# A change to a kernel

A Trainium2 kernel in raw Bass. Each change is traced through the code before it is run; then its result is given, and at the end why.

## The inputs

From the reference program:

~~~python
kernel_name = 'mk_early_fusion_d1_tok_img768_r4_188ae3'
~~~

The reference program's inputs, by name, type and shape:

~~~text
x: float32 [8, 3, 112, 112]
txt: float32 [8, 128, 192]
L0_tok_W: float32 [768, 192]
L0_tok_b: float32 [192]
L0_tok_positions: float32 [1, 192, 14, 14]
L0_tok_cls_embedding: float32 [1, 1, 192]
L0_attn_e: float32 [2, 512, 192]
L0_attn_p: float32 [2, 512, 192]
L0_attn_ln_w: float32 [192]
L0_attn_W_qk: float32 [12, 192]
L0_attn_W_o: float32 [192, 2304]
L0_attn_wte: float32 [50257, 192]
L0_ffn_gate_w: float32 [192, 16]
L0_ffn_gate_b: float32 [16]
L0_ffn_bias: float32 [16]
L0_ffn_Wu: float32 [16, 192, 128]
L0_ffn_bu: float32 [16, 128]
L0_ffn_Wg: float32 [16, 192, 128]
L0_ffn_bg: float32 [16, 128]
L0_ffn_Wd: float32 [16, 128, 192]
L0_ffn_bd: float32 [16, 192]
L0_ffn_sWu: float32 [192, 128]
L0_ffn_sbu: float32 [128]
L0_ffn_sWg: float32 [192, 128]
L0_ffn_sbg: float32 [128]
L0_ffn_sWd: float32 [128, 192]
L0_ffn_sbd: float32 [192]
~~~

## The kernel

This version passes the check below. Parts that the changes do not touch are left out, as marked.

~~~python
import math
from contextlib import ExitStack
import numpy as np
import concourse.bass as bass
from concourse import mybir
F32 = mybir.dt.float32
F32R = mybir.dt.float32r
BF16 = mybir.dt.bfloat16
ALU = mybir.AluOpType
ACT = mybir.ActivationFunctionType
AX = mybir.AxisListType
P = 128
EPS = 1e-5
MASKED = -1e30
NEVER = -3e38
class Tally:
    def __init__(self, sem):
        self.sem, self.base, self.n = sem, 0, 0
    @property
    def at(self):
        return self.base + self.n
    def mark(self, ins):
        ins.then_inc(self.sem, 1)
        self.n += 1
def early_fusion_kernel(nc, x, txt, tok_W, tok_b, tok_pos, ln_w, W_qk, W_o, wte,
                        gate_w, gate_b, bias, experts, bdown, rows, out):
# ... lines 27 to 33 stand in the diff
    TAIL = S - P
    NH = W_qk.shape[1] // 2
    EB = E - P
    V = wte.shape[0]
    NW, _, WX = experts.shape
    NE = NW - 1
    HID = P
    GRP = 4
    UPB = NH // GRP
    UPP = 2 * UPB
    SP = P + 64
    CW = 2 * S
    TT = 2 * TAIL
# ... lines 47 to 53 left out
    assert TAIL <= 64 and EB == 64 and WX == 4 * HID + E + 2 and WROWS == WR * NCHUNK and NH == GRP * UPB
    assert PAIRS == 4 and KX == 6 and NPOS <= 64
    NT = 3 * PAIRS
# ... lines 57 to 59 left out
    GROUP = [[(sum(ROWS_OF[GT * g:GT * g + j]), ROWS_OF[GT * g + j]) for j in range(GT)] for g in range(NG)]
    WIDE = [sum(n for _, n in tiles) for tiles in GROUP]
    GW = max(WIDE)
# ... lines 63 to 66 left out
    WAH0 = 6
    EARLY = 4
    HELD = 3
    WSUM = 81
    RING = 4
    STEPS = NW
# ... lines 73 to 75 left out
    with ExitStack() as ctx:
# ... lines 77 to 80 left out
        bank = [ctx.enter_context(nc.psum_tensor(f"bank{n}", [P, 512], F32)) for n in range(8)]
# ... lines 82 to 92 left out
        sign = sb("sign", [P, 1])
# ... lines 94 to 97 left out
        with ExitStack() as plain:
            area_a, area_b, area_o, area_w, area_k, area_t, area_e, area_p = [plain.enter_context(nc.sbuf_tensor(n, [P, c], F32)) for n, c in sizes]
# ... lines 100 to 122 left out
        hin = sb("hin", [P, B, 2, E])
        htail = sb("htail", [P, PAIRS, E])
# ... lines 125 to 142 left out
        pT1 = sb("pT1", [P, GRP, TAIL])
        oT = part_of(area_o, 0, P, NCH, CW)
        ximg = area_o[:, 0:PAIRS * KX * P].rearrange("p (i k t) -> p i k t", i=PAIRS, k=KX)
# ... lines 146 to 149 left out
        xf = hin[:].rearrange("p b c e -> p (b c e)").rearrange("p (t e) -> p t e", t=NT)
# ... lines 151 to 168 left out
        def projected(i, t):
            if t == 2:
                return bank[5][0:TT, 0:E]
            return bank[7][:, 0:E] if t == 0 and i < PAIRS - 1 else bank[4][:, t * E:(t + 1) * E]
        def expert_at(e, plain):
# ... lines 174 to 176 left out
            else:
                region, at = o, 2 * HID * (NW - WAH0) + (e - LATE) * WX
# ... lines 179 to 181 left out
        wah_early = sb("wah_early", [P, WAH0, 2, HID], F32R)
        wah_late = part_of(round_o, 0, P, NW - WAH0, 2, HID)
        def wah(e):
            return wah_early[:, e] if e < WAH0 else wah_late[:, e - WAH0]
        def wa(e):
            return wx(e)[:, 0:2 * HID].rearrange("p (c k) -> p c k", c=2)
        def wb(e):
            return wx(e)[:, 2 * HID:4 * HID].rearrange("p (c k) -> p c k", c=2)
        def wal(e):
            return expert_at(e, False)[:, 0:2 * HID].rearrange("p (c k) -> p c k", c=2)
        def wbs(e):
            return expert_at(e, False)[:, 2 * HID:4 * HID].rearrange("p (c k) -> p c k", c=2)
        def wd(e):
            return wx(e)[:, 4 * HID:4 * HID + E]
        def wda_low(e):
            return expert_at(e, False)[:, 4 * HID:4 * HID + P]
        def wdh(e):
            region, at = (round_e, 2 * P * e) if e < EARLY else (round_t, 2 * P * (e - EARLY))
            return region[:, at:at + 2 * P]
# ... lines 201 to 206 stand in the diff
        hid_high = part_of(round_p, 2 * GRP * P, P, HELD, GW)
        wT = area_b[:, 5 * GW:6 * GW]
        wTr = round_b[:, 6 * GW:7 * GW]
        summed_a, summed_b = [area_p[:, n * GW:(n + 1) * GW] for n in range(2)]
        fa = z[:].rearrange("p b c e -> p (b c e)")[:, 0:GW]
        fb = area_b[:, 7 * GW:8 * GW]
        wacc = part_of(area_w, 0, P, 2, WR, E)
        xah, xal, xbh, xbl = [part_of(round_w, 2 * n * GW, P, 2, GW) for n in range(4)]
        wbc = [area_w[:, (8 + r) * GW:(9 + r) * GW] for r in range(RING - 1)] + [area_b[:, 8 * GW:9 * GW]]
        s_const = sem("s_const")
        s_x = [sem(f"s_x{i}") for i in range(PAIRS)]
        s_tokw = sem("s_tokw")
# ... lines 219 to 222 left out
        s_text = [sem("s_text_first"), sem("s_text_rest")]
        s_tails = [sem("s_tails_first"), sem("s_tails_rest")]
# ... lines 225 to 249 left out
        ot_dve = sem("ot_dve")
# ... lines 251 to 271 left out
        wbc_in = [sem(f"wbc_in{r}") for r in range(RING)]
        weighted = sem("weighted")
        wh_ready = sem("wh_ready")
        wal_ready = sem("wal_ready")
        wbs_ready = sem("wbs_ready")
        up_ready = sem("up_ready")
        gt_ready = sem("gt_ready")
        silu_ready = sem("silu_ready")
# ... lines 280 to 287 left out
        biases_in = sem("biases_in")
        down_done = sem("down_done")
        summed_first = sem("summed_first")
        summed_second = sem("summed_second")
        turned_back = sem("turned_back")
        out_read = sem("out_read")
        out_done = sem("out_done")
        last_out = sem("last_out")
        dve_own = sem("dve_own")
        pool_own = sem("pool_own")
        block = ctx.enter_context(nc.Block())
        @block.sync
        def _(sp):
# ... lines 301 to 308 stand in the diff
            sp.wait_ge(s_small, 32)
            sp.dma_start(ximg[:, 1], x[1]).then_inc(s_x[1], 16)
            text_in(1, 2, B)
# ... lines 312 to 318 stand in the diff
            sp.dma_start(gbb[:], gate_b.rearrange("(a e) -> a e", a=1).broadcast_to([P, NE])).then_inc(s_small2, 16)
            sp.dma_start(rbias[:], bias.rearrange("(a e) -> a e", a=1).broadcast_to([P, NE])).then_inc(s_small2, 16)
            sp.dma_start(bdx[:], bdown).then_inc(s_small2, 16)
            for side in range(2):
                sp.wait_ge(wte_in[side], 8 * NCHUNK)
            for e in range(KEPT):
                sp.dma_start(wx(e), experts[e]).then_inc(w_in[e], 16)
            sp.wait_ge(scores_of[1], UPP * PAIRS)
            for e in range(KEPT, LATE):
                sp.dma_start(wx(e), experts[e]).then_inc(w_in[e], 16)
            for g in range(NG):
                sp.wait_ge(wT_ready, 2 * g + 1)
                sp.dma_start(rows[g, :, 0:WIDE[g]], wT[0:NE, 0:WIDE[g]]).then_inc(wrow_out, 16)
                sp.wait_ge(wrow_out, 16 * (g + 1))
                for e in range(NE):
                    m = NE * g + e
                    if m >= RING:
                        sp.wait_ge(weighted, m - RING + 1)
                    sp.dma_start(wbc[m % RING][:, 0:WIDE[g]],
                                 rows[g, e:e + 1, 0:WIDE[g]].broadcast_to([P, WIDE[g]])).then_inc(wbc_in[m % RING], 16)
                    if m == RING - 1:
                        sp.wait_ge(wo_done, 3 * PAIRS)
                        for late in range(LATE, NW):
                            sp.dma_start(wx(late), experts[late]).then_inc(w_in[late], 16)
            sp.wait_ge(out_read, 2 * NG - 1)
            sp.dma_start(out[:, NT - GT:NT - 2, :], R[:, NT - GT:NT - 2, :]).then_inc(last_out, 16)
            sp.wait_ge(out_done, 16 * (NG - 1))
            sp.wait_ge(last_out, 32)
        @block.gpsimd
        def _(pool):
# ... lines 349 to 355 left out
            own.mark(pool.memset(sign[:], 1.0))
# ... lines 357 to 374 left out
            own.mark(pool.affine_select(out=sign[:], in_=sign[:], compare_op=ALU.is_gt, fill=-1.0,
# ... lines 376 to 379 left out
            own.mark(pool.iota(nregi[:, 1:2], pattern=[[0, 1]], base=P + 1 - TAIL, channel_multiplier=1))
# ... lines 381 to 384 left out
            own.mark(pool.affine_select(out=shift[:, 1:2], in_=shift[:, 1:2], compare_op=ALU.is_ge, fill=float(TAIL),
                                        base=-TAIL, pattern=[[0, 1]], channel_multiplier=1))
# ... lines 387 to 391 left out
            own.mark(pool.tensor_tensor(nregf[:], nregf[:], shift[:], ALU.add))
# ... lines 393 to 398 left out
            def add_rows(c):
                side = c % 2
                if c >= 2:
                    pool.wait_ge(wte_in[side], 16 * (c // 2))
                    pool.dma_start(wacc[:, side], wte_v[c], accum_op=ALU.add,
# ... lines 404 to 422 left out
            def x_low_a(g):
                w = WIDE[g]
                pool.wait_ge(xfT_act, 4 * g + 2)
                pool.tensor_tensor(xal[:, g % 2, 0:w], fa[:, 0:w], xah[:, g % 2, 0:w].bitcast(F32), ALU.subtract).then_inc(x_low, 1)
            def x_low_b(g):
                w = WIDE[g]
                pool.wait_ge(xfT_act, 4 * g + 4)
                pool.tensor_tensor(xbl[:, g % 2, 0:w], fb[:, 0:w], xbh[:, g % 2, 0:w].bitcast(F32), ALU.subtract).then_inc(x_low, 1)
            def w_low(e):
                pool.wait_ge(wh_ready, 2 * e + 1)
# ... lines 433 to 437 left out
            def hidden_low(n):
                sl, w = n % HELD, WIDE[n // STEPS]
                pool.wait_ge(hid_high_ready, n + 1)
                pool.tensor_tensor(hid_low[:, sl, 0:w], hidT[:, sl, 0:w], hid_high[:, sl, 0:w].bitcast(F32),
# ... lines 442 to 448 left out
            rstd(ALL, FIRST + PAIRS)
# ... lines 450 to 453 left out
            rstd(ALL, FIRST + PAIRS + 1)
            down_low(2)
            down_low(3)
            for g in range(NG):
                for k in range(STEPS):
# ... lines 459 to 463 left out
                    if g == 0 and k + WAH0 < NW:
                        w_low(k + WAH0)
                    if g == 0 and k + EARLY < NW:
                        down_low(k + EARLY)
                    if g + 1 < NG:
# ... lines 469 to 472 left out
                        if k == 7 and g + 2 < NG:
                            rstd(ALL, FIRST + PAIRS + g + 2)
        @block.scalar
        def _(act):
            act.dma_start(wtok[:], tok_W).then_inc(s_tokw, 16)
            act.dma_start(postab[:], tok_pos).then_inc(s_pos, 16)
            act.dma_start(tokb[:], tok_b.rearrange("(a e) -> a e", a=1).broadcast_to([P, E])).then_inc(s_pos, 16)
            act.dma_start(w2[:], W_qk.rearrange("p (c h) -> p c h", c=2)).then_inc(s_small, 16)
            act.dma_start(lnw[:], ln_w.rearrange("(a e) -> a e", a=1).broadcast_to([P, E])).then_inc(s_small, 16)
            def turn_out(b, bt):
                act.wait_ge(xnT_psum, bt + 1)
                act.activation(xa[:, b, :], bank[7][:, 0:SP], ACT.Copy).then_inc(xnT_ready, 1)
                act.activation(xb[0:64, b, :], bank[7][0:64, SP:2 * SP], ACT.Copy)
                act.activation(xb[64:P, b, :], bank[7][0:64, SP:2 * SP], ACT.Copy).then_inc(xnT_ready, 1)
            def exps(u, U):
                sl = u % 2
                for k in range(2):
                    act.wait_ge(max_of[k], U + 1)
                    for j in range(2):
                        n = 2 * k + j
                        act.activation(pm[:, sl, n, :], pm[:, sl, n, :], ACT.Exp, scale=-1.0,
                                       bias=nmax[:, sl, n:n + 1], accum_out=psums[:, sl, n:n + 1])
                    act.activation(pt[:, sl, k, :], pt[:, sl, k, :], ACT.Exp, scale=-1.0, bias=nmax[:, sl, 4 + k:5 + k],
                                   accum_out=psums[:, sl, 4 + k:5 + k]).then_inc(exp_of[k], 1)
            def prob_out(u, U):
                act.wait_ge(turned_main, U + 1)
                at = 0 if u < UPB else TAIL
                act.activation(pT0[:, :, at:at + P], bank[2][:, :].rearrange("p (j t) -> p j t", j=GRP),
                               ACT.Copy).then_inc(probT_main, 1)
            def mix_out(u, U):
                g, b = u % UPB, u // UPB
                act.wait_ge(pv_done, 3 * U + 2)
                act.activation(oT[:, 6 * g:6 * g + 2, b * S:(b + 1) * S],
                               bank[4][:, 0:2 * S].rearrange("p (j t) -> p j t", j=2), ACT.Copy).then_inc(ot_act, 1)
            def queries_b(b, bt, groups):
                for g in groups:
                    for h in range(GRP * g, GRP * g + GRP):
                        side = ROWS[h % GRP // 2]
                        last = act.activation(qb[side, b, :, h, :], xb[side, b, :].rearrange("p (c t) -> p c t", c=3),
                                              ACT.Copy, scale=w2b[side, h:h + 1])
# ... lines 513 to 521 left out
            def features_a(g):
                w = WIDE[g]
                act.wait_ge(xfT_psum, 2 * g + 1)
                act.activation(fa[:, 0:w], bank[7][:, 0:w], ACT.Copy).then_inc(xfT_act, 1)
                act.activation(xah[:, g % 2, 0:w], bank[7][:, 0:w], ACT.Copy).then_inc(xfT_act, 1)
            def features_b(g):
                w = WIDE[g]
                act.wait_ge(xfT_psum, 2 * g + 2)
                act.activation(fb[:, 0:w], bank[7][:, 0:w], ACT.Copy).then_inc(xfT_act, 1)
                act.activation(xbh[:, g % 2, 0:w], bank[7][:, 0:w], ACT.Copy).then_inc(xfT_act, 1)
# ... lines 532 to 534 left out
            def rows_out(g):
                w = WIDE[g]
# ... lines 537 to 540 left out
                act.activation(wT[0:WSUM, 0:w], bank[7][0:WSUM, 0:w], ACT.Copy).then_inc(wT_ready, 1)
                act.activation(wTr[0:WSUM, 0:w], bank[7][0:WSUM, 0:w], ACT.Copy).then_inc(wT_ready, 1)
            def down_high(e):
                act.wait_ge(w_in[e], 16)
                act.activation(wdh(e)[:, 0:E], wd(e), ACT.Copy).then_inc(wdh_ready, 1)
            def hidden_high(n):
                sl, w = n % HELD, WIDE[n // STEPS]
                act.wait_ge(hid_ready, n + 1)
                act.activation(hid_high[:, sl, 0:w], hidT[:, sl, 0:w], ACT.Copy).then_inc(hid_high_ready, 1)
            def summed_out(g):
                act.wait_ge(down_done, STEPS * (g + 1))
                act.activation(summed_a[:, 0:WIDE[g]], bank[4][:, 0:WIDE[g]], ACT.Copy).then_inc(summed_first, 1)
                if g + 1 < NG:
                    act.activation(summed_b[:, 0:WIDE[g]], bank[5][:, 0:WIDE[g]], ACT.Copy).then_inc(summed_second, 1)
# ... lines 555 to 570 stand in the diff
                    exps(u + 1, U + u + 1)
                    if u >= 1:
                        mix_out(u - 1, U + u - 1)
                    prob_out(u, U + u)
                    if i == 0 and u < UPB:
                        act.wait_ge(xnT_ready, 4)
                        queries_b(1, 1, [u])
                    if u == 4 and not last:
                        turn_out(0, 2 * i + 2)
                    if u == 3 and last:
                        w_high(0)
                    if u == 3 and last:
# ... lines 583 to 602 left out
            for i in range(PAIRS - 1):
                pair(i, False)
            pair(PAIRS - 1, True)
# ... lines 606 to 613 left out
            act.activation(bdr[:], bdx[:], ACT.Copy).then_inc(bd_high, 1)
            rows_out(0)
            act.wait_ge(wo_done, 3 * PAIRS)
            for g in range(NG):
                for k in range(STEPS):
                    silu(STEPS * g + k, k)
                    if g == 0 and k + WAH0 < NW:
                        w_high(k + WAH0)
# ... lines 622 to 632 left out
                    hidden_high(STEPS * g + k)
# ... lines 634 to 639 left out
        def _(pe):
# ... lines 641 to 654 left out
            def turn_in(b, bt, i):
                pe.wait_ge(z_ready, 2 * i + b + 1)
                if i == 1:
                    pe.wait_ge(s_hin, PAIRS)
# ... lines 659 to 664 left out
            def scores(u, U):
# ... lines 666 to 668 left out
                for k in range(2):
# ... lines 670 to 672 left out
                    elif k:
# ... lines 674 to 678 left out
                pe.wait_ge(qb_ready, UPB * (2 * (U // UPP) + b) + g + 1)
# ... lines 680 to 689 left out
            def turn_probs(u, U):
                sl = u % 2
                pe.wait_ge(prob_main, U + 1)
                for j in range(GRP):
                    last = pe.transpose(bank[2][:, j * P:(j + 1) * P], pm[:, sl, j, :], ident[:])
                last.then_inc(turned_main, 1)
                pe.wait_ge(prob_tail, U + 1)
                for k in range(2):
                    pe.transpose(bank[3][:, k * P:(k + 1) * P], pt[:, sl, k, 0:P], ident[:])
                    last = pe.transpose(bank[3][0:TAIL, (2 + k) * P:(3 + k) * P], pt[:, sl, k, P:S], ident[:])
                last.then_inc(turned_tail, 1)
            def mix(u, U, i):
                b = u // UPB
                tl = slice(P, S) if b == 0 else slice(0, TAIL)
# ... lines 704 to 712 left out
                if U:
                    pe.wait_ge(ot_dve, 2 * U - 1)
# ... lines 715 to 721 left out
                for q in range(2):
                    if U:
                        pe.wait_ge(*((ot_act, U) if q == 0 else (ot_dve, 2 * U)))
# ... lines 725 to 753 left out
            def project(i, t, first=0, end=NCH):
# ... lines 755 to 757 left out
                if t == 0 and first == 0:
                    pe.wait_ge(ot_act, UPP * i + UPB)
                    pe.wait_ge(ot_dve, 2 * (UPP * i + UPB))
                    if i == PAIRS - 1:
                        pe.wait_ge(ot_act, UPP * PAIRS)
                    else:
                        pe.wait_ge(xnT_ready, 4 * i + 8)
                if t == 1 and first == 0:
                    pe.wait_ge(ot_act, UPP * (i + 1))
                    pe.wait_ge(ot_dve, 2 * UPP * (i + 1))
# ... lines 768 to 788 left out
            def mean_projected():
                pe.wait_ge(avg_ready, 1)
                pe.wait_ge(wbar_ready, 1)
                for c in range(3):
                    last = pe.matmul(bank[7][:, E:2 * E], avg[:, c // 2:c // 2 + 1].broadcast_to([P, P]), wbar[:, c, :],
                                     start=(c == 0), stop=(c == 2))
                last.then_inc(c_psum, 1)
            def pair(i, last):
                U = UPP * i
                for u in range(UPP - 1):
# ... lines 799 to 837 left out
            for i in range(PAIRS - 1):
                pair(i, False)
            pair(PAIRS - 1, True)
            def products(dst, c, g, e):
                w, p = WIDE[g], g % 2
                o = dst[:, 0:w]
                high, low, both = wah(e)[:, c], wal(e)[:, c], wbs(e)[:, c]
                pe.matmul(o, high, xah[:, p, 0:w], start=True, stop=False)
                pe.matmul(o, high, xal[:, p, 0:w], start=False, stop=False)
                pe.matmul(o, low, xah[:, p, 0:w], start=False, stop=False)
                pe.matmul(o, both, xbh[:, p, 0:w], start=False, stop=False)
                return pe.matmul(o, both, xbl[:, p, 0:w], start=False, stop=True)
            def up(n):
                sl, g, e = n % 2, n // STEPS, n % STEPS
                if g == 0:
                    pe.wait_ge(wh_ready, 2 * e + 2)
                    pe.wait_ge(wal_ready, e + 1)
                    pe.wait_ge(wbs_ready, e + 1)
# ... lines 856 to 862 stand in the diff
                sl, g, e = n % 2, n // STEPS, n % STEPS
                if n >= 2:
                    pe.wait_ge(hid_ready, n - 1)
                products(bank[2 + sl], 1, g, e).then_inc(gt_ready, 1)
            def down_high(n):
                sl, g, e = n % HELD, n // STEPS, n % STEPS
                w = WIDE[g]
                h, first = hid_high[:, sl, 0:w], e == 0
                pe.wait_ge(hid_high_ready, n + 1)
                if g == 0:
                    pe.wait_ge(wdl_ready, 2 * e + 2)
                if first and g == 0:
                    pe.wait_ge(proj_read, 3 * PAIRS)
                elif first:
# ... lines 877 to 881 left out
            def down_low(n):
                sl, g, e = n % HELD, n // STEPS, n % STEPS
                w = WIDE[g]
                h, last = hid_low[:, sl, 0:w], e == STEPS - 1
# ... lines 886 to 889 left out
            def down_biases(g):
                w = WIDE[g]
# ... lines 892 to 910 left out
            for g in range(NG):
                for k in range(STEPS):
                    n = STEPS * g + k
                    if n + 1 < STEPS * NG:
                        up(n + 1)
                    if n + 2 == STEPS * NG:
# ... lines 917 to 919 left out
                    if n + 2 < STEPS * NG:
# ... lines 921 to 936 left out
            down_low(STEPS * NG - 2)
            down_high(STEPS * NG - 1)
            down_low(STEPS * NG - 1)
            turn_back(NG - 1)
        @block.vector
        def _(dve):
            own = Tally(dve_own)
            def link(ins):
                own.mark(ins)
                dve.wait_ge(dve_own, own.at)
            dve.memset(hin[:, 0:2, 1, :], 0.0).then_inc(s_zero, 1)
            dve.memset(hin[:, 2:B, 1, :], 0.0).then_inc(s_zero, 1)
# ... lines 949 to 955 left out
            dve.wait_ge(dve_own, own.at)
            own.mark(dve.tensor_scalar(nnreg[:], nreg[:], -1.0, None, ALU.mult))
            def embeds_out(i):
                dve.wait_ge(s_embps, i + 1)
                for half in range(2):
                    rows = slice(64 * half, 64 * half + NPOS)
                    last = dve.tensor_tensor(hin[0:NPOS, 2 * i + half, 0, :], emb_bank[i][rows, 0:E], postab[rows, :], ALU.add)
                last.then_inc(s_hin, 1)
            def stats_begin(tiles, add, done=()):
# ... lines 965 to 968 left out
                dve.wait_ge(dve_own, own.at)
# ... lines 970 to 972 left out
                dve.wait_ge(dve_own, own.at)
                dve.tensor_scalar(ve[:, 0:n], mv[:, 0:n, 1], add, None, ALU.add).then_inc(var_ready, 1)
            def norm_begin(h, done=()):
                stats_begin([h[:, 0, 0, :], h[:, 0, 1, :], h[:, 1, 0, :], h[:, 1, 1, :]], EPS * EPS / (1.0 + EPS), done)
            def norm_end(i, h, batches=range(2)):
                dve.wait_ge(rstd_ready, FIRST + i)
                for b in batches:
                    for t in range(2):
                        own.mark(dve.tensor_scalar(z[:, b, t, :], h[:, b, t, :], mv[:, 2 * b + t, 0:1],
                                                   rs[:, 2 * b + t:2 * b + t + 1], ALU.subtract, ALU.mult))
                    dve.wait_ge(dve_own, own.at)
                    dve.tensor_tensor(z[:, b], z[:, b], lnw[:].rearrange("p (a e) -> p a e", a=1)
                                      .broadcast_to([P, 2, E]), ALU.mult).then_inc(z_ready, 1)
# ... lines 986 to 988 left out
            def queries(b, bt, groups=range(UPB)):
                dve.wait_ge(xnT_ready, 2 * bt + 1)
                for g in groups:
                    heads = slice(GRP * g, GRP * g + GRP)
                    keys = xa[:, b, :].rearrange("p (c a t) -> p c a t", c=3, a=1).broadcast_to([P, 3, GRP, 64])
                    scales = w2a[:, heads].rearrange("p (c j t) -> p c j t", c=1, t=1).broadcast_to([P, 3, GRP, 64])
                    dve.tensor_tensor(qa[:, b, :, heads, :], keys, scales, ALU.mult).then_inc(qa_ready, 1)
            def maxima(u, U):
                sl = u % 2
                if U >= 2:
                    dve.wait_ge(turned_tail, U - 1)
                for k in range(2):
                    dve.wait_ge(scores_of[k], U + 1)
                    for j in range(2):
                        n = 2 * k + j
                        dve.tensor_tensor_reduce(out=pm[:, sl, n, :], in0=SIDE[k][:, j * P:(j + 1) * P], in1=cmask[:], scale=-1.0,
                                                 scalar=-NEVER, op0=ALU.add, op1=ALU.min, accum_out=nmax[:, sl, n:n + 1])
                    dve.tensor_tensor_reduce(out=pt[:, sl, k, :], in0=SIDE_TAIL[k], in1=tmask[:, 0:S], scale=-1.0,
                                             scalar=-NEVER, op0=ALU.add, op1=ALU.min,
                                             accum_out=nmax[:, sl, GRP + k:GRP + k + 1]).then_inc(max_of[k], 1)
            def divide(u, U):
                sl = u % 2
                for k in range(2):
                    dve.wait_ge(exp_of[k], U + 1)
                link(dve.reciprocal(rsum[:], psums[:, sl, :]))
                dve.tensor_tensor(pm[:, sl], pm[:, sl],
                                  rsum[:, 0:GRP].rearrange("p (j a) -> p j a", a=1).broadcast_to([P, GRP, P]),
                                  ALU.mult).then_inc(prob_main, 1)
                dve.tensor_tensor(pt[:, sl], pt[:, sl],
                                  rsum[:, GRP:GRP + 2].rearrange("p (j a) -> p j a", a=1).broadcast_to([P, 2, S]),
                                  ALU.mult).then_inc(prob_tail, 1)
            def tails_out(u, U):
                at = P if u < UPB else 0
                dve.wait_ge(turned_tail, U + 1)
                dve.tensor_copy(pT0[:, :, at:at + TAIL], bank[3][:, 0:2 * P].rearrange("p (j t) -> p j t", j=GRP)
                                [:, :, 0:TAIL]).then_inc(probT_tail, 1)
                dve.tensor_copy(pT1[0:TAIL, :, :], bank[3][0:TAIL, 2 * P:4 * P].rearrange("p (j t) -> p j t", j=GRP)
                                [:, :, 0:TAIL]).then_inc(probT_tail, 1)
            def mix_out(u, U):
                g, b = u % UPB, u // UPB
                dve.wait_ge(pv_done, 3 * U + 1)
                dve.tensor_copy(oT[:, 6 * g + 2:6 * g + 6:3, b * S:(b + 1) * S],
                                bank[6][:, 0:2 * S].rearrange("p (q t) -> p q t", q=2)).then_inc(ot_dve, 1)
                dve.wait_ge(pv_done, 3 * U + 3)
                dve.tensor_copy(oT[:, 6 * g + 3:6 * g + 5, b * S:(b + 1) * S],
                                bank[5][:, 0:2 * S].rearrange("p (j t) -> p j t", j=2)).then_inc(ot_dve, 1)
            def residual(i, tiles):
                for t in tiles:
                    dve.wait_ge(wo_done, 3 * i + (max(t, 1) if i == PAIRS - 1 else t) + 1)
                    n, m = COLS[t][1], t // 2
                    src = projected(i, t)
                    old = hin[:, 2 * i + t, 0, :] if t < 2 else htail[0:n, i, :]
                    dve.scalar_tensor_tensor(out=R[0:n, 3 * i + t, :], in0=src, scalar=nreg[0:n, m:m + 1], in1=old,
                                             op0=ALU.mult, op1=ALU.add).then_inc(proj_read, 1)
            def logits(g):
# ... lines 1044 to 1051 left out
                for j, end in runs:
                    n, k = GROUP[g][j][1], end - j
                    own.mark(dve.tensor_tensor(lg[0:n, j:end, :], bank[7][0:n, j * NE:end * NE].rearrange("p (t e) -> p t e", t=k),
                                               gbb[0:n, :].rearrange("p (a e) -> p a e", a=1).broadcast_to([n, k, NE]), ALU.add))
                dve.wait_ge(dve_own, own.at)
            def tiles_of(g):
                return [R[0:GROUP[g][j][1], GT * g + j, :] for j in range(GT)]
            def correct(g):
                dve.wait_ge(proj_read, GT * (g + 1))
                for j, tile in enumerate(tiles_of(g)):
                    n, m = GROUP[g][j][1], (GT * g + j) % 3 // 2
                    own.mark(dve.scalar_tensor_tensor(out=tile, in0=cbc[0:n, :], scalar=nnreg[0:n, m:m + 1],
                                                      in1=tile, op0=ALU.mult, op1=ALU.add))
            def statistics(g):
                dve.wait_ge(dve_own, own.at)
                stats_begin(tiles_of(g), EPS)
            def experts_in(g, part=range(GT)):
                dve.wait_ge(rstd_ready, FIRST + PAIRS + g)
                for j in part:
                    n, tile = GROUP[g][j][1], tiles_of(g)[j]
                    dve.tensor_scalar(xf[0:n, GT * g + j, 0:E], tile, mv[0:n, j, 0:1], rs[0:n, j:j + 1],
                                      ALU.subtract, ALU.mult)
                    last = dve.tensor_scalar(xf[0:n, GT * g + j, E:2 * P], tile[:, P:E], mv[0:n, j, 0:1],
                                             rs[0:n, j:j + 1], ALU.subtract, ALU.mult)
                if j == GT - 1:
                    last.then_inc(xf_ready, 1)
# ... lines 1078 to 1090 stand in the diff
                dve.wait_ge(gt_ready, n + 1)
                if e:
                    dve.wait_ge(weighted, n - n // STEPS)
                else:
                    dve.wait_ge(silu_ready, n + 1)
                if n >= HELD:
                    dve.wait_ge(down_done, n - HELD + 1)
                w = WIDE[n // STEPS]
                dve.scalar_tensor_tensor(out=hidT[:, n % HELD, 0:w], in0=bank[2 + sl][:, 0:w], scalar=bcol(e, 1),
                                         in1=sil[:, sl, 0:w], op0=ALU.add, op1=ALU.mult).then_inc(hid_ready, 1)
            def summed_out(g):
                dve.wait_ge(down_done, STEPS * (g + 1))
                dve.tensor_copy(summed_b[:, 0:WIDE[g]], bank[5][:, 0:WIDE[g]]).then_inc(summed_second, 1)
            def hidden_low(n):
                sl, w = n % HELD, WIDE[n // STEPS]
                dve.wait_ge(hid_high_ready, n + 1)
                if n == STEPS:
                    dve.wait_ge(hid_low_ready, STEPS)
                dve.scalar_tensor_tensor(out=hid_low[:, sl, 0:w], in0=hidT[:, sl, 0:w], scalar=1.0,
                                         in1=hid_high[:, sl, 0:w].bitcast(F32), op0=ALU.mult, op1=ALU.subtract).then_inc(hid_low_ready, 1)
            def row_lows(g):
                w = WIDE[g]
# ... lines 1113 to 1115 left out
            def finish(g):
                for half in range(2):
                    dve.wait_ge(turned_back, 2 * g + half + 1)
                    tiles = R[:, GT * g + 2 * half:GT * g + 2 * half + 2, :]
                    link(dve.tensor_tensor(tiles, back(half)[:, :, 0:E], tiles, ALU.add))
                    dve.tensor_tensor(tiles[:, :, P:E], back(half)[:, :, E:2 * P], tiles[:, :, P:E], ALU.add).then_inc(out_read, 1)
            def variance(tiles, at):
                for t in tiles:
                    own.mark(dve.bn_stats(st[:, t, :], hin[:, t // 2, t % 2, :]))
                dve.wait_ge(dve_own, own.at)
# ... lines 1126 to 1128 left out
                dve.wait_ge(dve_own, own.at)
                dve.tensor_scalar(ve[:, at], mv[:, at, 1], EPS * EPS / (1.0 + EPS), None, ALU.add).then_inc(var_ready, 1)
            def normal(t):
                b, c = t // 2, t % 2
                link(dve.tensor_scalar(z[:, b, c, :], hin[:, b, c, :], mv[:, t, 0:1], rs[:, t:t + 1], ALU.subtract, ALU.mult))
                return dve.tensor_tensor(z[:, b, c, :], z[:, b, c, :], lnw[:], ALU.mult)
            def first_embed(half):
                rows = slice(64 * half, 64 * half + NPOS)
                return dve.tensor_tensor(hin[0:NPOS, half, 0, :], emb_bank[0][rows, 0:E], postab[rows, :], ALU.add)
            dve.wait_ge(s_tails[0], 16)
            variance((1, 3), OPENING[0])
            dve.wait_ge(s_pos, 32)
            own.mark(dve.tensor_tensor(postab[:], postab[:], tokb[:], ALU.add))
# ... lines 1142 to 1151 stand in the diff
            dve.wait_ge(rstd_ready, 2)
            normal(0).then_inc(z_ready, 1)
            dve.scalar_tensor_tensor(out=w2[:], in0=w2[:], scalar=SCALE, in1=w2[:], op0=ALU.mult,
                                     op1=ALU.mult).then_inc(s_w2, 1)
            first_embed(1).then_inc(s_hin, 1)
            dve.wait_ge(s_hin, 1)
            variance((2,), OPENING[2])
            dve.wait_ge(s_w2, 1)
            dve.wait_ge(xnT_ready, 1)
            for j in range(0, GRP, 2):
                keys = xa[:, 0, :].rearrange("p (c a t) -> p c a t", c=3, a=1).broadcast_to([P, 3, 2, 64])
                scales = w2a[:, j:j + 2].rearrange("p (c j t) -> p c j t", c=1, t=1).broadcast_to([P, 3, 2, 64])
                dve.tensor_tensor(qa[:, 0, :, j:j + 2, :], keys, scales, ALU.mult).then_inc(qa_ready if j else qa_first, 1)
            link(normal(3))
            dve.wait_ge(rstd_ready, 3)
            normal(2).then_inc(z_ready, 1)
            keep(0, 0)
            queries(0, 0, [1])
# ... lines 1170 to 1175 stand in the diff
            def softmax_start(i):
                link(dve.tensor_reduce(mx[:], lg[:], AX.X, ALU.max))
                dve.tensor_tensor(lg[:], lg[:], rows(mx[:], NE), ALU.subtract).then_inc(nmx_ready, 1)
            def softmax_end(i):
                dve.wait_ge(gexp, i + 1)
                link(dve.tensor_reduce(mx[:], sc[:], AX.X, ALU.add))
                link(dve.reciprocal(mx[:], mx[:]))
                link(dve.tensor_tensor(sc[:], sc[:], rows(mx[:], NE), ALU.mult))
                link(dve.tensor_tensor(sel[:], sc[:],
                                       rbias[:].rearrange("p (a e) -> p a e", a=1).broadcast_to([P, GT, NE]), ALU.add))
                own.mark(dve.tensor_scalar(sc[:], sc[:], ROUTE, None, ALU.mult))
                link(dve.tensor_reduce(gs[:], sel[:].rearrange("p t (g a) -> p t g a", a=2), AX.X, ALU.add))
            def first_four(v, n):
# ... lines 1189 to 1191 left out
                dve.wait_ge(dve_own, own.at)
                fourth = top8[:, :, TOPK - 1:TOPK].broadcast_to([P, GT, n])
                own.mark(dve.tensor_tensor(scan[:, 0, :, PAD:PAD + n], v[:, :, 0:n], fourth, ALU.is_equal))
                own.mark(dve.tensor_tensor(c, v[:, :, 0:n], fourth, ALU.is_equal))
                link(dve.tensor_tensor(a, v[:, :, 0:n], fourth, ALU.is_gt))
                own.mark(dve.tensor_reduce(room[:], a, AX.X, ALU.add))
            def first_of_ties(n):
                a, c = above[:, :, 0:n], tied[:, :, 0:n]
                dve.wait_ge(dve_own, own.at)
                side, step = 0, 1
                while step < n:
                    link(dve.tensor_tensor(scan[:, 1 - side, :, PAD:PAD + n], scan[:, side, :, PAD:PAD + n],
                                           scan[:, side, :, PAD - step:PAD - step + n], ALU.add))
                    side, step = 1 - side, 2 * step
                link(dve.tensor_tensor(scan[:, side, :, PAD:PAD + n], scan[:, side, :, PAD:PAD + n], rows(room[:], n),
                                       ALU.add))
                link(dve.scalar_tensor_tensor(out=c, in0=scan[:, side, :, PAD:PAD + n], scalar=float(TOPK), in1=c,
                                              op0=ALU.is_le, op1=ALU.mult))
                link(dve.tensor_tensor(a, a, c, ALU.add))
            def keep_groups():
                pairs = above[:, :, 0:TG].rearrange("p t (g a) -> p t g a", a=1).broadcast_to([P, GT, TG, 2])
                link(dve.tensor_tensor(sel[:].rearrange("p t (g a) -> p t g a", a=2),
                                       sel[:].rearrange("p t (g a) -> p t g a", a=2), pairs, ALU.mult))
                link(dve.tensor_scalar(gs[:], above[:, :, 0:TG], -1.0, -NEVER, ALU.add, ALU.mult))
                pairs = gs[:].rearrange("p t (g a) -> p t g a", a=1).broadcast_to([P, GT, TG, 2])
                link(dve.tensor_tensor(sel[:].rearrange("p t (g a) -> p t g a", a=2),
                                       sel[:].rearrange("p t (g a) -> p t g a", a=2), pairs, ALU.add))
            def weights_out(g):
                if g:
                    dve.wait_ge(wT_psum, g)
                def thrice(v):
                    return v[:].rearrange("p t (r e) -> p t r e", r=1).broadcast_to([P, GT, 3, NE])
                dve.tensor_tensor(wts[:].rearrange("p t (r e) -> p t r e", r=3)[:, :, :, 0:NE], thrice(above), thrice(sc),
                                  ALU.mult).then_inc(wts_ready, 1)
            def pair(i, last, norms, sums=False):
                U = UPP * i
                for u in range(UPP - 1):
                    divide(u, U + u)
                    maxima(u + 1, U + u + 1)
                    if u >= 1:
                        mix_out(u - 1, U + u - 1)
                    if u == 0 and i:
                        residual(i - 1, [2])
                    if u == 4 and last:
                        dve.wait_ge(avg_psum, 1)
                        dve.tensor_copy(avg[:], bank[7][:, 0:2]).then_inc(avg_ready, 1)
                    if i == 0 and u < 2:
                        embeds_out(2 + u)
                    tails_out(u, U + u)
                    if u == 4 and not last:
                        queries(0, 2 * i + 2, [0])
# ... lines 1243 to 1250 stand in the diff
                        if u < 3:
                            link(dve.tensor_tensor(wbar[:], woT[:, 0:3, :] if u == 0 else wbar[:],
                                                   woT[:, 3 * u + 3:3 * u + 6, :], ALU.add))
                        else:
                            done = dve.tensor_tensor(wbar[:], wbar[:], woT[:, 3 * u + 3:3 * u + 6, :], ALU.add)
                            if u == 3:
                                link(done)
                            else:
                                done.then_inc(wbar_ready, 1)
                    if last:
                        if u == 1:
                            for side in range(2):
                                dve.wait_ge(wte_in[side], 8 * NCHUNK)
                        if u in (1, 2):
                            half = slice(WR // 2 * (u - 1), WR // 2 * u)
                            own.mark(dve.tensor_tensor(wacc[:, 0, half, :], wacc[:, 0, half, :], wacc[:, 1, half, :], ALU.add))
                        if u == 3:
                            part = wacc[:, 0]
                            dve.wait_ge(dve_own, own.at)
                            link(dve.tensor_tensor(part[:, 0:7, :], part[:, 0:7, :], part[:, 7:14, :], ALU.add))
                            dve.tensor_tensor(part[:, 0:3, :], part[:, 0:3, :], part[:, 4:7, :],
                                              ALU.add).then_inc(wsum_ready, 1)
# ... lines 1273 to 1275 left out
                    if not last:
                        at = u - (2 if i == 0 else 1)
                        if at in (0, 1):
                            norm_end(i + 1, hin[:, 2 * i + 2:2 * i + 4], [at])
# ... lines 1280 to 1286 left out
                else:
                    dve.wait_ge(c_psum, 1)
                    link(dve.tensor_copy(cbc[:], bank[7][:, E:2 * E]))
# ... lines 1290 to 1292 left out
                if not last:
# ... lines 1294 to 1296 left out
                    if norms:
                        norm_begin(hin[:, 2 * i + 4:2 * i + 6])
# ... lines 1299 to 1314 left out
            for i in range(PAIRS - 1):
                pair(i, False, i + 2 < PAIRS, i + 2 == PAIRS)
            pair(PAIRS - 1, True, False)
# ... lines 1318 to 1320 left out
            for g in range(NG):
                for k in range(STEPS):
                    n = STEPS * g + k
# ... lines 1324 to 1326 left out
                    if n > STEPS:
                        hidden_low(n - 1)
                    if g == 0 and k + WAH0 < NW:
                        w_stack(k + WAH0)
# ... lines 1331 to 1356 left out
            hidden_low(STEPS * NG - 1)
            summed_out(NG - 1)
            finish(NG - 1)
_INS = ['x', 'txt', 'L0_tok_W', 'L0_tok_b', 'L0_tok_positions', 'L0_attn_ln_w', 'L0_attn_W_qk',
# ... lines 1361 to 1380 left out
def _head_rows(w):
# ... lines 1382 to 1384 left out
    return np.concatenate([t[:, :, 0:P], low], axis=1).reshape(-1, P, e).transpose(1, 0, 2)
_LAID = {'x': _patches, 'txt': lambda t: t.transpose(1, 0, 2), 'L0_tok_W': lambda w: w.reshape(-1, P, w.shape[1]).transpose(1, 0, 2),
         'L0_tok_positions': _positions, 'L0_attn_W_qk': _head_scales, 'L0_attn_W_o': _head_rows}
def _experts(Wu, bu, Wg, bg, Wd, sWu, sbu, sWg, sbg, sWd):
    up, gt, dn = [np.concatenate([s[None], w]) for s, w in ((sWu, Wu), (sWg, Wg), (sWd, Wd))]
    b1, b2 = [np.concatenate([s[None], w])[:, :, None] for s, w in ((sbu, bu), (sbg, bg))]
    low = np.concatenate([up[:, P:], gt[:, P:]], axis=2)
    return np.concatenate([up[:, 0:P], gt[:, 0:P], np.concatenate([low, low], axis=1), dn, b1, b2], axis=2)
# ... lines 1393 to 1395 left out
        i, k = b // 2, b % 2
        rows = r[:, 3 * i + k]
        out[b, 1:50], out[b, 0], out[b, 50:P] = rows[0:49], rows[49], rows[50:P]
        out[b, P:] = r[50 * k:50 * k + 50, 3 * i + 2]
    return out
def kernel(**inputs):
    import numpy as _np
    import concourse.bacc as _bacc
    from concourse import mybir as _mybir
    from concourse.bass_utils import run_bass_kernel_spmd as _run
    nc = _bacc.Bacc("TRN2", target_bir_lowering=False, num_devices=1)
    arrays, args = {}, []
# ... lines 1408 to 1414 stand in the diff
    given['L0_ffn_gate_w'] = _np.concatenate([ffn['gate_w'], _np.zeros((64, 16), _np.float32)])
    for name in _INS:
        a = _np.ascontiguousarray(_LAID[name](given[name]) if name in _LAID else given[name])
        arrays[f"in_{name}_dram"] = a
        args.append(nc.dram_tensor(f"in_{name}_dram", a.shape, _mybir.dt.from_np(a.dtype), kind="ExternalInput").ap())
    args.append(nc.dram_tensor("gate_rows", [3, 16, 484], _mybir.dt.float32).ap())
    for i, (shape, dtype) in enumerate(_OUTS):
        dt = _mybir.dt.from_np(_np.dtype(dtype))
        args.append(nc.dram_tensor(f"out_{i}_dram", shape, dt, kind="ExternalOutput").ap())
    early_fusion_kernel(nc, *args)
    r = _run(nc, [arrays], core_ids=[0])
    return _tokens(_np.asarray(r.results[0]["out_0_dram"]))
~~~

## The check

Each version is built for the chip and then run in the instruction-level simulator with its race detector on. The run must end, and the outputs must be finite and agree with the reference within bounds. A version can fail by a data race, a semaphore race, a deadlock, NaN or inf, wrong values, a read of memory that it has not written, or a refusal by the build. The simulator fills memory that was never written with NaN and refuses most reads of bytes that still belong to an earlier tile. The race detector takes semaphore waits and drains, with what follows from them, as order. Queue order serves between TensorE's matmuls and transposes, except in the row-tile case below; on another engine it does not order a compute instruction's write after an earlier compute instruction's read, whatever the distance. It also counts as data races, when nothing orders them, two engines on one PSUM bank and 32-partition quadrant, reads included; two matmuls from different row tiles of one tiling mode into one bank and quadrant; and two Pool instructions in which different Q7 cores both read or both write the same 16 partitions, the cores being counted from each operand's start partition. A wait on an engine's compute instruction covers its earlier compute instructions. Most reads of SBUF or PSUM bytes last written under another tensor's name are refused, padding included.

## Change 1, to the kernel above

~~~diff
--- before.py
+++ after.py
@@ -27,7 +27,7 @@
     PAIRS, _, KX, _ = x.shape
     B = 2 * PAIRS
     NTXT, _, E = txt.shape
-    NTXT -= 1
+    NTXT -= 2
     NPOS = 49
     NIMG = 1 + NPOS
     S = NIMG + NTXT
@@ -201,6 +201,9 @@
         def bcol(e, c):
             return wx(e)[:, 4 * HID + E + c:4 * HID + E + c + 1]
         wbt = sb("wbt", [P, 2, 2, HID], F32R)
+        wbt_late = bank[6][:, :].rearrange("p (s c k) -> p s c k", s=2, c=2)
+        def turned_sign(e):
+            return wbt[:, e % 2].bitcast(F32) if e < WAH0 else wbt_late[:, e % 2]
         sil = part_of(area_b, 0, P, 2, GW)
         hidT = part_of(area_b, 2 * GW, P, HELD, GW)
         hid_low = part_of(round_b, 2 * GW, P, HELD, GW)
@@ -301,8 +304,8 @@
             TM = P - NIMG
             def text_in(n, b0, b1):
                 sp.wait_ge(s_zero, n + 1)
-                sp.dma_start(hin[0:TAIL, b0:b1, 1, :], txt[TM + 1:NTXT + 1, b0:b1, :]).then_inc(s_tails[n], 16)
-                sp.dma_start(hin[NPOS:P, b0:b1, 0, :], txt[0:TM + 1, b0:b1, :]).then_inc(s_text[n], 16)
+                sp.dma_start(hin[0:TAIL, b0:b1, 1, :], txt[TM + 2:NTXT + 2, b0:b1, :]).then_inc(s_tails[n], 16)
+                sp.dma_start(hin[NPOS - 1:P, b0:b1, 0, :], txt[0:TM + 2, b0:b1, :]).then_inc(s_text[n], 16)
             sp.dma_start(ximg[:, 0], x[0]).then_inc(s_x[0], 16)
             text_in(0, 0, 2)
             sp.wait_ge(s_pos, 32)
@@ -312,7 +315,7 @@
             for i in range(2, PAIRS):
                 sp.dma_start(ximg[:, i], x[i]).then_inc(s_x[i], 16)
             for k in range(2):
-                sp.dma_start(htail[TAIL * k:TAIL * k + TAIL, :, :], txt[TM + 1:NTXT + 1, k::2, :]).then_inc(s_text[1], 16)
+                sp.dma_start(htail[TAIL * k:TAIL * k + TAIL, :, :], txt[TM + 2:NTXT + 2, k::2, :]).then_inc(s_tails[1], 16)
             sp.dma_start(woT[:], W_o).then_inc(s_wo, 16)
             sp.dma_start(gwa[:], gate_w[0:P, :]).then_inc(s_small2, 16)
             sp.dma_start(gwb[:], gate_w[P:2 * P, :]).then_inc(s_small2, 16)
@@ -555,16 +558,20 @@
             def w_high(e):
                 act.wait_ge(w_in[e], 16)
                 act.activation(wah(e), wa(e), ACT.Copy).then_inc(wh_ready, 1)
+                if e == WAH0:
+                    act.wait_ge(ot_dve, 2 * UPP * PAIRS)
                 if e >= 2:
-                    act.wait_ge(wbs_ready, e - 1)
-                act.activation(wbt[:, e % 2], wb(e), ACT.Copy, scale=sign[:, 0:1]).then_inc(wh_ready, 1)
+                    act.wait_ge(wbs_ready, e - 1 if e < WAH0 else e)
+                signed = wbt[:, e % 2] if e < WAH0 else wbt_late[:, e % 2].bitcast(F32R)
+                act.activation(signed, wb(e), ACT.Copy, scale=sign[:, 0:1]).then_inc(wh_ready, 1)
             def silu(n, e):
                 sl = n % 2
+                w = WIDE[n // STEPS]
                 act.wait_ge(up_ready, n + 1)
-                if n >= 2:
+                if e == 0 and n:
                     act.wait_ge(hid_ready, n - 1)
-                w = WIDE[n // STEPS]
-                act.activation(sil[:, sl, 0:w], bank[sl][:, 0:w], ACT.Silu, bias=bcol(e, 0)).then_inc(silu_ready, 1)
+                dst = bank[sl][:, 0:w] if e else sil[:, sl, 0:w]
+                act.activation(dst, bank[sl][:, 0:w], ACT.Silu, bias=bcol(e, 0)).then_inc(silu_ready, 1)
             def pair(i, last):
                 U = UPP * i
                 for u in range(UPP - 1):
@@ -856,7 +863,9 @@
                 if e == 0:
                     pe.wait_ge(xfT_act, 4 * g + 4)
                     pe.wait_ge(x_low, 2 * g + 2)
-                if n >= 2:
+                if n >= 2 and (n - 2) % STEPS:
+                    pe.wait_ge(weighted, n - 2 - (n - 2) // STEPS)
+                elif n >= 2:
                     pe.wait_ge(silu_ready, n - 1)
                 products(bank[sl], 0, g, e).then_inc(up_ready, 1)
             def gate_of(n):
@@ -1078,13 +1087,13 @@
             def w_stack(e):
                 dve.wait_ge(wh_ready, 2 * e + 2)
                 dve.scalar_tensor_tensor(out=wbs(e), in0=wb(e), scalar=upper[:, 0:1],
-                                         in1=wbt[:, e % 2].bitcast(F32), op0=ALU.mult, op1=ALU.add).then_inc(wbs_ready, 1)
+                                         in1=turned_sign(e), op0=ALU.mult, op1=ALU.add).then_inc(wbs_ready, 1)
             def weigh(n):
                 m = n - n // STEPS - 1
                 dve.wait_ge(silu_ready, n + 1)
                 dve.wait_ge(wbc_in[m % RING], 16 * (m // RING + 1))
                 w = WIDE[n // STEPS]
-                dve.scalar_tensor_tensor(out=sil[:, n % 2, 0:w], in0=sil[:, n % 2, 0:w], scalar=1.0, in1=wbc[m % RING][:, 0:w],
+                dve.scalar_tensor_tensor(out=sil[:, n % 2, 0:w], in0=bank[n % 2][:, 0:w], scalar=1.0, in1=wbc[m % RING][:, 0:w],
                                          op0=ALU.mult, op1=ALU.mult).then_inc(weighted, 1)
             def fuse(n):
                 sl, e = n % 2, n % STEPS
@@ -1142,10 +1151,9 @@
             dve.wait_ge(s_small, 32)
             own.mark(dve.tensor_scalar(lnw[:], lnw[:], (1.0 + EPS) ** -0.5, None, ALU.mult))
             dve.wait_ge(dve_own, own.at)
+            dve.wait_ge(s_text[0], 16)
             dve.wait_ge(s_embps, 1)
-            own.mark(first_embed(0))
-            dve.wait_ge(s_text[0], 16)
-            dve.wait_ge(dve_own, own.at)
+            link(first_embed(0))
             variance((0,), OPENING[1])
             dve.wait_ge(rstd_ready, 1)
             link(normal(1))
@@ -1170,6 +1178,7 @@
             maxima(0, 0)
             queries(0, 0, [2])
             keep(1, 0)
+            dve.wait_ge(s_text[1], 16)
             embeds_out(1)
             def rows(v, n):
                 return v.rearrange("p (t a) -> p t a", a=1).broadcast_to([P, GT, n])
@@ -1243,8 +1252,7 @@
                     if i == 0 and u < UPB:
                         queries(1, 1, [u])
                     if i == 0 and u == 0:
-                        dve.wait_ge(s_text[1], 48)
-                        dve.wait_ge(s_tails[1], 16)
+                        dve.wait_ge(s_tails[1], 48)
                         dve.wait_ge(s_hin, 2)
                         norm_begin(hin[:, 2:4])
                     if sums:
@@ -1408,7 +1416,7 @@
     given = {name: _np.asarray(a) for name, a in inputs.items()}
     ffn = {name[len('L0_ffn_'):]: a for name, a in given.items() if name.startswith('L0_ffn_')}
     given['experts'] = _experts(*[ffn[n] for n in ('Wu', 'bu', 'Wg', 'bg', 'Wd', 'sWu', 'sbu', 'sWg', 'sbg', 'sWd')])
-    given['txt'] = _np.concatenate([_np.broadcast_to(given['L0_tok_cls_embedding'], (8, 1, 192)), given['txt']], axis=1)
+    given['txt'] = _np.concatenate([_np.broadcast_to(given['L0_tok_cls_embedding'], (8, 2, 192)), given['txt']], axis=1)
     given['bdown'] = _np.zeros((P, 192), _np.float32)
     for part in range(3):
         given['bdown'][32 * part:32 * part + 17] = _np.concatenate([ffn['bd'], ffn['sbd'][None]])
~~~

### Trace

1. Hunks in order.
   - `NTXT -= 2`.
   - New names `wbt_late` (all of `bank[6]`) and `turned_sign`.
   - `text_in` starts at hin row 48, and its txt indices rise by one.
   - The two htail DMAs move from `s_text[1]` to `s_tails[1]`.
   - `w_high` writes bank 6 for e >= 6, with waits on `ot_dve` and `wbs_ready`.
   - `silu` works in place in `bank[sl]` unless e == 0, and its `hid_ready` wait is kept only for e == 0.
   - PE `up` waits on `weighted`.
   - `w_stack` and `weigh` read PSUM.
   - The opening reorders `s_text[0]` and `first_embed(0)`.
   - `s_text[1]` 16 is awaited before `embeds_out(1)`.
   - Pair 0 waits `s_tails[1]` 48.
   - The host prepends two cls rows.

2. Text geometry. `_tokens` places 50 tail rows, so TAIL = 50, S = 178, NIMG = 50, NTXT = 128, TM = 78. The host array has 130 rows, and 130 - 2 = 128 keeps S. `hin[48:128]` has 80 rows and the source `txt[0:80]` has 80. Row 48 and row 49 get cls, and row 50 gets the first text token, as before. Tails take `txt[80:130]`, 50 rows, starting at text token 78. The htail slices match. The output map still takes row 49 as cls.

3. Does the spare cls survive in row 48, or race with the embedding? Both embed helpers write `hin[0:NPOS]`, which is rows 0..48, so row 48 has two writers.
   - Batches 0 and 1: DVE now waits `s_text[0]` 16 before `first_embed(0)`, and `first_embed(1)` is later in the same queue.
   - Batches 2..7: `text_in(1, 2, B)` is one DMA on `s_text[1]`, and DVE waits 16 before `embeds_out(1)`. `embeds_out(2)` and `embeds_out(3)` follow.
   - The embedding therefore lands last everywhere. `link(first_embed(0))` also waits for it before `variance((0,))`.

4. Semaphore totals. `s_text[1]` now totals 16. `s_tails[1]` gets one tail DMA plus two htail DMAs, 48 in all, and the wait asks for exactly 48, so no partial mix of increments can meet it. The Trainium skill's DMA page says that only the full increment means landed data, and each wait asks for the full one. htail is first read in `residual(0, ...)`, after that wait. SP issues these DMAs behind `s_zero`, `s_pos` and `s_small`, none of which depends on `embeds_out(1)`, so the new DVE wait cannot close a cycle.

5. Bank 6 as storage. 2 * 2 * 128 = 512 fp32 fill one bank. ACT writes it as F32R, a 4-byte type, which the Trainium skill's PSUM page allows. DVE `w_stack` has in0 in SBUF and in1 in PSUM, so there is one PSUM tensor input. `weigh` likewise has one.

6. Is bank 6 free when `w_high(6)` runs? The printed user is `mix_out`, which reads `bank[6]` after `pv_done` 3U+1. UPP * PAIRS = 24 units, with two `ot_dve` increments each, make 48. The wait is `2 * UPP * PAIRS` = 48, so every read, and the matmul behind it, is complete. DVE's mixes belong to `pair`, before the expert loop, so the wait can be met. The banks of `back(half)` stand in left-out lines. If bank 6 is one of them, `turn_back(0)` follows the finished group 0, and PE `up(16)` has by then waited `wbs_ready` 17, which covers all late DVE reads and the ACT writes they waited for.

7. Can ACT write one half of bank 6 while DVE reads the other?
   - e = 6: wait `wbs_ready` 6, `w_stack(5)` done.
   - e = 7: wait 7, `w_stack(6)` done, which read slot 0; ACT writes slot 1.
   - e = 16: wait 16, `w_stack(15)` done.
   - DVE waits `wh_ready` 2e+2 the other way. The accesses strictly alternate, so there is no collision.
   - The wait is one step tighter than before. ACT step k issues `silu(k)` before `w_high(k+6)`, and DVE reaches `w_stack(k+5)` in its step k-1. Even a `weigh(k)` ahead of that has its silu already issued. No cycle appears in the printed lines.

8. Banks 0 and 1. The chain for n with e != 0 is: PE `up(n)`, `up_ready`, ACT in-place Silu, `silu_ready`, DVE `weigh(n)`, `weighted`, PE `up(n+2)`.
   - up(2): (0) % 17 = 0, so it waits `silu_ready` 1. Step 0 is read only by ACT.
   - up(3): `weighted` 1, which is `weigh(1)`.
   - up(18): previous 16, `weighted` 16, which is `weigh(16)`.
   - up(19): previous 17, `silu_ready` 18.
   - up(20): previous 18, `weighted` 17; after sixteen in group 0, the seventeenth is `weigh(18)`.
   - Each wait names the last reader. Writes and reads of one bank are never concurrent.

9. The removed `hid_ready` wait. `weigh(n)` now makes the first write of `sil[n % 2]`, and `fuse(n-2)` reads that slot on the same engine. DVE queue order does not order that write after the read. Is there a semaphore path? ACT runs `hidden_high(n-1)` at the end of step n-1, unconditionally in the k loop, and it waits `hid_ready` n, meaning `fuse(n-1)` is done. `silu(n)` comes after it on ACT, and `weigh(n)` waits `silu_ready` n+1. For n = 5 this gives `hid_ready` 5, covering `fuse(3)` and `fuse(4)`. Across the boundary, `weigh(18)` is covered by `hid_ready` 18. For e == 0, `silu(17)` keeps `hid_ready` 16, covering `fuse(15)`. Slot 1's very first write, `weigh(1)`, inherits ACT's `wo_done` wait through `silu_ready`, so the old contents of `area_b` are retired as before.

10. Does the PE wait on `weighted` deadlock? `up(n+1)` needs `weigh(n-1)`, which needs its wbc row and earlier fuses. The ring waits `weighted` m-3. For group 1, `up(20)` is the first to need a group 1 row, and `weigh(18)` needed that row already. `fuse(n-2)` needs `down_done` n-4, whose matmuls were issued steps earlier by the order seen at the loop's end. The DVE tail work between fuse and weigh is left out, so an unlucky placement there cannot be excluded, but no printed line shows one.

11. Values. Silu in fp32 PSUM equals Silu in SBUF, and `weigh` multiplies it once. The F32R view of bank 6 keeps the declared rounding on write, and `turned_sign` reads it back as F32, matching the old bitcast. Slots 0 and 1 are chosen by e % 2 on both sides.

12. Weighing: the riskiest new access is `weigh(n)` overwriting `sil` after `fuse(n-2)`. It is closed by `act.wait_ge(hid_ready, n + 1)` in `hidden_high`, ahead of the next silu. Bank 6 is closed by `wbs_ready` e. The remaining doubt is in left-out loop lines and bank 6 users. The forecast is a pass.

Verdict before the run: it passes the check (chance of passing: 82 in 100).

### Result

The version passed the check. It also gave the right result on a Trainium2 chip.

## Why change 1 passed

A near version failed with a semaphore race:

~~~text
SemaphoreRace: DVE (I-3718) waits for semaphore $111 s_text_rest >= 16, which can be met by SP (I-61) (incremented it to 16) and also by SP (I-65) (incremented it to 48): on hardware the wait may pass after either.
~~~

From that version to this one:

~~~diff
--- before.py
+++ after.py
@@ -316,5 +316,5 @@
                 sp.dma_start(ximg[:, i], x[i]).then_inc(s_x[i], 16)
             for k in range(2):
-                sp.dma_start(htail[TAIL * k:TAIL * k + TAIL, :, :], txt[TM + 2:NTXT + 2, k::2, :]).then_inc(s_text[1], 16)
+                sp.dma_start(htail[TAIL * k:TAIL * k + TAIL, :, :], txt[TM + 2:NTXT + 2, k::2, :]).then_inc(s_tails[1], 16)
             sp.dma_start(woT[:], W_o).then_inc(s_wo, 16)
             sp.dma_start(gwa[:], gate_w[0:P, :]).then_inc(s_small2, 16)
@@ -1253,6 +1253,5 @@
                         queries(1, 1, [u])
                     if i == 0 and u == 0:
-                        dve.wait_ge(s_text[1], 48)
-                        dve.wait_ge(s_tails[1], 16)
+                        dve.wait_ge(s_tails[1], 48)
                         dve.wait_ge(s_hin, 2)
                         norm_begin(hin[:, 2:4])
~~~

The easiest place to break was the new `dve.wait_ge(s_text[1], 16)` before `embeds_out(1)`. The text DMA now starts at `hin[NPOS - 1:P, ...]`, row 48, and the embedding also writes row 48 through `hin[0:NPOS, ...]`. The embedding must land last.

In the near version both htail DMAs also incremented `s_text[1]`, for a total of 48. The message says the wait for 16 could be met by I-61 (to 16) or I-65 (to 48). These are likely the `text_in` DMA and the second htail DMA.

The rule is in the message and in the Trainium skill's DMA page: engines finish independently, so increments from a later DMA on one semaphore can fill the count before the first has landed. On a chip, text could then land over the embedding in row 48 (not run).

Here `.then_inc(s_tails[1], 16)` leaves 16 as the total of `s_text[1]`. `s_tails[1]` gets 3 × 16 = 48, and its one printed wait asks for all 48. Before the change, `s_text[1]` was safe because its wait asked for the full 48 and `s_tails[1]` had only 16.

The trace in hindsight. The decisive step is 4, with step 3 naming the two writers of row 48. Recounted: 48 `ot_dve` increments from 24 units, `weighted` 17 reached by `weigh(18)`, and `hid_ready` 18 ahead of `weigh(18)` all agree with the code. Step 6 leaves the banks of `back(half)` open, and steps 7 and 10 lean on left-out DVE loop lines. The simulator run settles for its checker that no race, collision or deadlock arises there; the chip run shows a right result, not the absence of a race.

To carry over. When a wait for a partial total is added on a DMA semaphore, list every DMA that increments it. Each DMA that the wait does not count must be ordered after the wait or after the DMAs that it counts; otherwise the wait needs the full sum, or the early one needs its own semaphore.
